# A change to a kernel

A Trainium2 kernel in Tile for eight cores. Each change is traced through the code before it is run; then its result is given, and at the end why.

## The inputs

From the reference program:

~~~python
kernel_name = 'mk_prb_d1_jaxref_r4_4adf6a'
~~~

The reference program's inputs, by name, type and shape, before any split over the cores:

~~~text
L0_attn_x: bfloat16 [1, 2048, 512]
L0_attn_x_q: bfloat16 [1, 1, 512]
L0_attn_x_k: bfloat16 [1, 1, 512]
L0_attn_x_v: bfloat16 [1, 1, 512]
L0_attn_Wq: bfloat16 [512, 512]
L0_attn_Wk: bfloat16 [512, 512]
L0_attn_Wv: bfloat16 [512, 512]
L0_attn_emb0: bfloat16 [1, 1, 512]
L0_attn_emb1: bfloat16 [1, 1, 512]
L0_ffn_Wr: bfloat16 [64, 512]
L0_ffn_router_bias: bfloat16 [64]
L0_ffn_affinity: bfloat16 [64, 4]
L0_ffn_te_W1: bfloat16 [256, 512]
L0_ffn_te_b1: bfloat16 [256]
L0_ffn_te_W2: bfloat16 [4, 256]
L0_ffn_te_b2: bfloat16 [4]
L0_ffn_Wg: bfloat16 [64, 512, 128]
L0_ffn_Wu: bfloat16 [64, 512, 128]
L0_ffn_Wd: bfloat16 [64, 128, 512]
L0_ffn_Sg: bfloat16 [2, 512, 512]
L0_ffn_Su: bfloat16 [2, 512, 512]
L0_ffn_Sd: bfloat16 [2, 512, 512]
~~~

## The kernel

This version passes the check below. Parts that the changes do not touch are left out, as marked.

~~~python
import numpy as np
import ml_dtypes
import concourse.bass as bass
from concourse import mybir
from concourse.kernels.custom_comms.mesh import (
    tile_mesh_allgather_device,
    tile_mesh_alltoall_device,
)
BF = mybir.dt.bfloat16
F32 = mybir.dt.float32
I32 = mybir.dt.int32
U32 = mybir.dt.uint32
ALU = mybir.AluOpType
ACTF = mybir.ActivationFunctionType
AX = mybir.AxisListType
ALL = [list(range(8))]
NT = 18
CAP = 288
NX = NT - 8
T = 2048
TH = 0.001
def input_shard_spec():
    return {"L0_attn_x": (None, ("core_a", "core_b", "hbm"), None)}
def kernel(tc, ins, outs):
# ... lines 25 to 30 left out
    rows = lambda a: np.tile(np.asarray(a, dtype=np.float64)[None, :], (128, 1))
# ... lines 32 to 44 left out
    def build(parts, dt):
        off, o = {}, 0
        for n, a in parts:
            off[n] = (o, a.shape[1])
            o += a.shape[1]
        return off, np.concatenate([a for _, a in parts], 1).astype(dt)
# ... lines 51 to 56 left out
    xn_own_d = nc.dram_tensor("xn_own_d", [256, 512], BF)
    ret_d = nc.dram_tensor("ret_d", [8 * CAP, 512], BF)
    xn_all_d = ret_d[0:T, :]
    rcv_d = nc.dram_tensor("rcv_d", [8 * CAP + 128, 512], BF)
    from contextlib import ExitStack
    with ExitStack() as st:
        cst = st.enter_context(tc.tile_pool(name="cst", bufs=1))
        wk = st.enter_context(tc.tile_pool(name="wk", bufs=2))
        ps = st.enter_context(tc.tile_pool(name="ps", bufs=1, space=bass.MemoryType.PSUM))
        def ps1(tag, shape, dt=F32):
            return ps.tile(list(shape), dt, tag=tag, bufs=2 if tag in "Sg" else 1, name="ps" + tag)
        def psS(shape=(128, 512), dt=F32):
            return ps1("S", shape, dt)
        turn = [0]
        def psR(shape=(128, 512), dt=F32):
            turn[0] += 1
            return ps1("Sg"[turn[0] % 2], shape, dt)
        ET = mybir.EngineType
        with tc.manual_schedule():
            def after(dma, ev):
                tc.add_manual_dep(getattr(dma, "ins", dma), getattr(ev, "ins", ev).name, mybir.DependencyInfo(mybir.DependencyClass.Sync, mybir.DependencyReason.DATA), reason="keep the DMA rings short")
            cbt = cst.tile(list(cb.shape), BF, name="cbt")
            cft = cst.tile(list(cf.shape), F32, name="cft")
            B = lambda n: cbt[:, offb[n][0]:offb[n][0] + offb[n][1]]
            C = lambda n: cft[:, offf[n][0]:offf[n][0] + offf[n][1]]
            xo = cst.tile([128, 2, 512], BF, name="xo")
            Wr_n = cst.tile([64, 512], BF, name="Wr_n")
            te1_n = cst.tile([128, 2, 512], BF, name="te1_n")
            te2_n = cst.tile([4, 256], BF, name="te2_n")
            aff = cst.tile([128, 64, 4], BF, name="aff")
            b1 = cst.tile([128, 2], BF, name="b1")
            b2 = cst.tile([128, 4], BF, name="b2")
            rb = cst.tile([128, 64], BF, name="rb")
            bef = cst.tile([1, 1024], BF, name="bef")
            ownm = cst.tile([128, 16], F32, name="ownm")
            mix = cst.tile([128, 3, 4], BF, name="mix")
            wn = {c: cst.tile([128, 4, 512], BF, name="wn" + c) for c in "qkv"}
            def load_wn(c):
                return nc.sync.dma_start(out=wn[c][:], in_=ins["L0_attn_W" + c][:, :].rearrange("(o p) d -> p o d", p=128))
            nc.sync.dma_start(out=xo[:], in_=x[0].rearrange("(i p) d -> p i d", p=128))
# ... lines 97 to 107 left out
            kbt = cst.tile([65, T], BF, name="kbt")
            qb = cst.tile([65, T], BF, name="qb")
            va = cst.tile([128, 16, 65], BF, name="va")
            zero = cst.tile([128, 512], BF, name="zero")
# ... lines 112 to 116 left out
            warm = cst.tile([1, 2], F32, name="warm")
            nc.gpsimd.memset(warm[:], 0.0)
            nc.scalar.activation(warm[:, 0:1], warm[:, 0:1], ACTF.Gelu)
            bs = cst.tile([128, 2, 6], F32, name="bs")
            mv = cst.tile([128, 2, 2], F32, name="mv")
# ... lines 122 to 125 left out
            rs = cst.tile([128, 2], F32, name="rs")
            ve = cst.tile([128, 2], F32, name="ve")
            nc.vector.tensor_scalar(ve[:], mv[:, :, 1], 1e-5, None, op0=ALU.add)
            mh = cst.tile([128, 2], F32, name="mh")
            nc.gpsimd.memset(mh[:], -0.5)
            nc.gpsimd.tensor_tensor(rs[:], ve[:], mh[:], op=ALU.pow)
            xn = cst.tile([128, 2, 512], BF, name="xn")
            for i in range(2):
                nc.vector.tensor_scalar(xn[:, i, :], xo[:, i, :], mv[:, i, 0:1], rs[:, i:i + 1], op0=ALU.subtract, op1=ALU.mult)
            xT = cst.tile([128, 4, 256], BF, name="xT")
# ... lines 136 to 143 left out
            WrT = cst.tile([128, 4, 64], BF, name="WrT")
            nc.vector.tensor_copy(WrT[:], pw[:])
            te1T = cst.tile([128, 4, 256], BF, name="te1T")
# ... lines 147 to 154 left out
            te2T = cst.tile([128, 2, 4], F32, name="te2T")
# ... lines 156 to 159 left out
                    nc.tensor.matmul(pm[:, k:k + 1], xn[:, i, k * 128:(k + 1) * 128], B("ones")[:, 0:1], start=(i == 0), stop=(i == 1))
            for k in range(4):
                nc.tensor.matmul(pm[:, 4 + k:5 + k], xn[:, 1, k * 128:(k + 1) * 128], identb[:, 127:128], start=True, stop=True)
            xms = cst.tile([128, 8], F32, name="xms")
            ev_xms = nc.vector.tensor_copy(xms[:], pm[:])
            xma = cst.tile([128, 8, 8], F32, name="xma")
# ... lines 166 to 171 left out
            emb = cst.tile([128, 2, 512], BF, name="emb")
            embh = cst.tile([128, 2, 64], BF, name="embh")
# ... lines 174 to 178 left out
            WgS = cst.tile([128, 2, 8, 4, 128], BF, name="WgS")
            WdS = cst.tile([128, 8, 512], BF, name="WdS")
            Sgu = cst.tile([128, 2, 2, 4, 512], BF, name="Sgu", tag="big0")
            Sg, Su = Sgu[:, 0], Sgu[:, 1]
            Sd = cst.tile([128, 2, 4, 512], BF, name="Sd")
            def load_w(w, h):
                nmn = ("Wg", "Wu")[w]
                return nc.sync.dma_start(out=WgS[:, w, h * 4:h * 4 + 4].rearrange("p e k f -> p e (k f)"), in_=ins["L0_ffn_" + nmn][bass.ds(pid * 8 + h * 4, 4), :, :].rearrange("e (p k) f -> p e (k f)", k=4))
            def load_d(h):
                return nc.sync.dma_start(out=WdS[:, h * 4:h * 4 + 4], in_=ins["L0_ffn_Wd"][bass.ds(pid * 8 + h * 4, 4), :, :].rearrange("e f d -> f e d"))
            def load_s(tl, nmn, i):
                return nc.sync.dma_start(out=tl[:, i], in_=ins["L0_ffn_" + nmn][i].rearrange("(k p) d -> p k d", p=128))
            tile_mesh_allgather_device(tc, xn_all_d, xn_own_d[:, :], replica_groups=ALL)
            xnT = cst.tile([128, 4, 257], BF, name="xnT")
# ... lines 193 to 197 left out
            mixf = cst.tile([128, 3, 4], F32, name="mixf")
            nc.vector.tensor_copy(mixf[:], mix[:])
            D = cst.tile([128, 4, 256], BF, name="D")
            inT = cst.tile([128, 3, 4, 256], BF, name="inT")
            def mixin(ci):
                for k in range(4):
                    nc.scalar.activation(inT[:, ci, k, :], D[:, k, :], ACTF.Copy, scale=mixf[:, ci, k:k + 1])
            def mixadd(ci):
                nc.vector.tensor_add(inT[:, ci, :, :], inT[:, ci, :, :], xnT[:, :, 1:257])
            wT = {c: cst.tile([128, 4, 512], BF, name=f"wT{c}") for c in "qkv"}
            def wtrans(c):
                for h in range(2):
                    ptw = psR((128, 2, 512), BF)
                    for k in range(2):
                        for o in range(4):
                            nc.tensor.transpose(ptw[:, k, o * 128:(o + 1) * 128], wn[c][:, o, (2 * h + k) * 128:(2 * h + k + 1) * 128], identb)
                    nc.scalar.copy(wT[c][:, 2 * h:2 * h + 2, :], ptw[:])
            pr = ps1("o", [128, 3, 64])
            for k in range(4):
                nc.tensor.matmul(pr[:, 2, :], B("ones"), WrT[:, k, :], start=(k == 0), stop=(k == 3))
# ... lines 218 to 220 left out
            cs = cst.tile([128, 64], F32, name="cs")
            nc.vector.tensor_copy(cs[:], pr[:, 2, :])
            Lraw = cst.tile([128, 2, 64], F32, name="Lraw")
            nm = cst.tile([128, 2], F32, name="nm")
            nc.vector.tensor_scalar(nm[:], mv[:, :, 0], -1.0, None, op0=ALU.mult)
            for i in range(2):
                tmp = wk.tile([128, 64], F32, name="tmpl")
                nc.vector.scalar_tensor_tensor(tmp[:], cs[:], nm[:, i:i + 1], pr[:, i, :], op0=ALU.mult, op1=ALU.add)
                nc.vector.tensor_scalar(Lraw[:, i, :], tmp[:], rs[:, i:i + 1], None, op0=ALU.mult)
            LBr = cst.tile([128, 2, 64], F32, name="LBr")
# ... lines 231 to 233 left out
            xmT = cst.tile([128, 4], F32, name="xmT")
            nc.vector.tensor_reduce(out=xmT[:], in_=xma[:, :, 0:4].rearrange("p r k -> p k r"), axis=AX.X, op=ALU.add)
            xmh = cst.tile([128, 2, 4], BF, name="xmh")
            nc.vector.tensor_copy(xmh[:, 0, :], xmT[:])
            nc.vector.tensor_sub(xmh[:, 1, :], xmT[:], xmh[:, 0, :])
            prv = cst.tile([128, 4, 8], F32, name="prv")
# ... lines 240 to 248 left out
            h1 = cst.tile([128, 2, 128], F32, name="h1")
# ... lines 250 to 252 left out
            for o in range(2):
                nc.tensor.matmul(pz[:], h1[:, o, :], te2T[:, o, :], start=(o == 0), stop=(o == 1))
            nc.scalar.activation(warm[:, 1:2], warm[:, 1:2], ACTF.Exp)
            z = cst.tile([128, 4], F32, name="z")
            ev_z = nc.vector.tensor_add(z[:], pz[:], b2[:])
            zm = cst.tile([128, 4], F32, name="zm")
            nc.vector.tensor_reduce(out=zm[:, 0:1], in_=z[:], axis=AX.X, op=ALU.max, negate=True)
            nc.scalar.activation(z[:], z[:], ACTF.Exp, bias=zm[:, 0:1], accum_out=zm[:, 1:2])
            mixin(0)
            wtrans("k")
# ... lines 263 to 265 left out
            dom = cst.tile([128, 64], F32, name="dom")
# ... lines 267 to 269 left out
            mixadd(0)
            after(load_wn("v"), ev_z)
            qks = cst.tile([128, 8, 256], BF, name="qks")
            qks4 = qks[:].rearrange("p (m two) t -> p two m t", two=2)
            def qk(ci, c, hs=None):
                for h in (range(2) if hs is None else hs):
                    pq = psR((128, 2, 256))
                    for m in range(2):
                        for k in range(4):
                            nc.tensor.matmul(pq[:, m, :], wT[c][:, k, (2 * h + m) * 128:(2 * h + m + 1) * 128], inT[:, ci, k, :], start=(k == 0), stop=(k == 3))
                    for two in range(2):
                        nc.scalar.copy(qks4[ci * 64:(ci + 1) * 64, two, 2 * h:2 * h + 2], pq[two * 64:(two + 1) * 64])
            qk(0, "q", (0,))
            LB = cst.tile([128, 2, 64], F32, name="LB")
            nc.vector.tensor_tensor(LB[:], LBr[:], bc2(dom[:]), op=ALU.add)
            v8 = cst.tile([128, 2, 8], F32, name="v8")
            rep = cst.tile([128, 2, 64], F32, name="rep")
            for i in range(2):
                nc.vector.max(v8[:, i, :], LB[:, i, :])
            nc.vector.memset(v8[:, :, 4:8], 3.0e38)
            for i in range(2):
                nc.vector.match_replace(out=rep[:, i, :], in_to_replace=v8[:, i, :], in_values=LB[:, i, :], imm_value=-3.0e38)
            M = cst.tile([128, 2, 64], BF, name="M")
            nc.vector.tensor_tensor(M[:], LB[:], rep[:], op=ALU.is_gt)
            pk = ps1("y", [128, 3, 64])
            for i in range(2):
                nc.tensor.matmul(pk[:, 0, :], B("ones"), M[:, i, :], start=(i == 0), stop=(i == 1))
            qk(0, "q", (1,))
            cown = cst.tile([1, 64], BF, name="cown")
            nc.vector.tensor_copy(cown[:], pk[0:1, 0, :])
            embm = cst.tile([128, 512], F32, name="embm")
            base = cst.tile([128, 2, 512], F32, name="base")
            cnt = cst.tile([1, 8, 64], BF, name="cnt")
            tile_mesh_allgather_device(tc, cnt[:], cown[:], "R p e -> S p R e", replica_groups=ALL)
            nc.gpsimd.tensor_tensor(embm[:], emb[:, 0, :], emb[:, 1, :], op=ALU.add)
            nc.gpsimd.tensor_scalar(embm[:], embm[:], 0.5, None, op0=ALU.mult)
            for i in range(2):
                nc.gpsimd.tensor_tensor(base[:, i, :], embm[:], xo[:, i, :], op=ALU.add)
            nc.tensor.matmul(pk[:, 1, :], B("ustr"), M[:, 0, :], start=True, stop=True)
            nc.tensor.matmul(pk[:, 2, :], B("ones"), M[:, 0, :], start=True, stop=False)
            nc.tensor.matmul(pk[:, 2, :], B("ustr"), M[:, 1, :], start=False, stop=True)
            pb = ps1("t", [128, 2, 64])
            inc = cst.tile([128, 2, 64], BF, name="inc")
            Mf = M[:].rearrange("p i e -> p (i e)")
            incf = inc[:].rearrange("p i e -> p (i e)")
            nc.vector.tensor_tensor_scan(incf, B("rm64"), Mf, 0.0, op0=ALU.mult, op1=ALU.add)
            rk = cst.tile([128, 3, 64], F32, name="rk")
            nc.vector.tensor_copy(rk[:], pk[:])
            nc.vector.tensor_mul(incf, incf, Mf)
            for w in range(2):
                for r in range(8):
                    nc.tensor.matmul(pb[:, w, :], B("ones")[0:1, :] if w else bef[:, r * 128:(r + 1) * 128], cnt[:, r, :], start=(r == 0), stop=(r == 7))
            mixadd(1)
            qk(1, "k")
            mixin(2)
            wtrans("v")
            A = cst.tile([128, 8, 256], BF, name="A", tag="te1T")
            tile_mesh_alltoall_device(tc, A[:], qks[:], "R p S t -> S p R t", replica_groups=ALL)
            loc = cst.tile([128, 64], F32, name="loc")
            nc.vector.tensor_tensor_scan(loc[:], B("rm8"), rk[:, 0, :], 0.0, op0=ALU.mult, op1=ALU.add)
            nc.vector.tensor_sub(loc[:], loc[:], rk[:, 0, :])
            Qp = cst.tile([128, 2, 64], F32, name="Qp")
            nc.vector.tensor_tensor(Qp[:], rk[:, 1:3, :], bc2(loc[:]), op=ALU.add)
            nc.vector.tensor_scalar(Qp[:], Qp[:], 511.0, -256.0, op0=ALU.min, op1=ALU.add)
            def pick(dst, src):
                for i in range(2):
                    for j in range(4):
                        junk = wk.tile([128, 64], F32, name="junk", bufs=4)
                        nc.vector.scalar_tensor_tensor(junk[:], inc[:, i, :], float(j + 1), src[:, i, :], op0=ALU.is_equal, op1=ALU.mult, accum_out=dst[:, i * 4 + j:i * 4 + j + 1])
            w8 = lambda n, dt=F32: cst.tile([128, 8], dt, name=n)
            nti = cst.tile([128, 2, 64], I32, name="nti")
# ... lines 341 to 343 left out
            ntx = cst.tile([128, 64], F32, name="ntx")
            nc.vector.tensor_scalar(ntx[:], nti[:, 1, :], -1.0, 0.0, op0=ALU.add, op1=ALU.max)
            gr = cst.tile([128, 2, 64], F32, name="gr")
            nc.vector.tensor_tensor(gr[:], rk[:, 1:3, :], bc2(pb[:, 0, :]), op=ALU.add)
            Xi = cst.tile([128, 64], F32, name="Xi")
            nc.vector.tensor_tensor_scan(Xi[:], B("rm8"), ntx[:], 0.0, op0=ALU.mult, op1=ALU.add)
            dd = cst.tile([128, 64], F32, name="dd")
# ... lines 351 to 353 left out
            tt = cst.tile([128, 2, 64], F32, name="tt")
            nc.vector.scalar_tensor_tensor(tt[:], gr[:], 128.0, bc2(dd[:]), op0=ALU.is_ge, op1=ALU.mult)
            nc.vector.tensor_tensor(gr[:], gr[:], bc2(C("b1c")), op=ALU.add)
            nc.vector.tensor_tensor(tt[:], tt[:], gr[:], op=ALU.add)
            nc.vector.scalar_tensor_tensor(tt[:], Qp[:], 65536.0, tt[:], op0=ALU.mult, op1=ALU.add)
            load_s(Su, "Su", 0)
            pj = w8("pj")
            pick(pj, tt)
            pji = cst.tile([128, 5, 8], I32, name="pji")
            nc.vector.tensor_copy(pji[:, 0, :], pj[:])
# ... lines 364 to 367 left out
            hl = cst.tile([128, 4, 8], F32, name="hl")
# ... lines 369 to 371 left out
            nc.vector.tensor_scalar(ovq[:], hl[:, 2, :], CAP - 256.0, 1.0e6, op0=ALU.is_ge, op1=ALU.mult)
            nc.vector.tensor_scalar(v1[:], hl[:, 2, :], 0.0, -2.0, op0=ALU.is_ge, op1=ALU.mult)
            nc.vector.tensor_add(hl[:, 0, :], hl[:, 0, :], ovq[:])
            nc.vector.scalar_tensor_tensor(v1[:], v1[:], 1.0, C("tl1"), op0=ALU.add, op1=ALU.mult)
            hb = cst.tile([128, 4, 8], BF, name="hb")
            nc.vector.tensor_copy(hb[:, 1, :], hl[:, 1, :])
            nc.vector.tensor_copy(hb[:, 2, :], v1[:])
            nc.vector.tensor_copy(hb[:, 3, :], v2)
            mixadd(2)
            vs = cst.tile([128, 2, 512], BF, name="vs", tag="xT")
            for i in range(2):
                pv_ = psR()
                for k in range(4):
                    nc.tensor.matmul(pv_[:], inT[:, 2, k, i * 128:(i + 1) * 128], wT["v"][:, k, :], start=(k == 0), stop=(k == 3))
                nc.scalar.activation(vs[:, i, :], pv_[:], ACTF.Tanh, scale=0.5)
            tile_mesh_alltoall_device(tc, va[:].rearrange("p (r i) f -> p r i f", i=2)[:, :, :, 0:64], vs[:], "R p i (S f) -> S p R i f", replica_groups=ALL)
            shg = cst.tile([128, 8, 256], BF, name="shg", tag="wTk")
            shu = cst.tile([128, 8, 2, 256], BF, name="shu")
            def shared_in(m):
                pg = psR((128, 2, 256))
                for w, tl in ((0, Sg), (1, Su)):
                    for k in range(4):
                        nc.tensor.matmul(pg[:, w, :], tl[:, m // 4, k, (m % 4) * 128:(m % 4 + 1) * 128], xnT[:, k, 1:257], start=(k == 0), stop=(k == 3))
                nc.scalar.activation(shg[:, m, :], pg[:, 0, :], ACTF.Tanh, scale=0.5)
                nc.scalar.copy(shu[:, m], pg[:])
            for m in range(4):
                shared_in(m)
            load_w(0, 0)
            after(load_w(1, 0), ev_hl)
            load_d(0)
            oh0 = cst.tile([128, 8, 128], BF, name="oh0", tag="D")
            oh = cst.tile([128, 2, 8, 128], BF, name="oh", tag="wnv")
            hoh = cst.tile([128, 8, 8 * NT], BF, name="hoh", tag="bef")
            ptb = ps1("o", [128, 2, 8 * NT])
            b8 = lambda ap, n: ap.unsqueeze(2).to_broadcast([128, 8, n])
            nc.vector.tensor_tensor(oh0[:], B("iota128").unsqueeze(1).to_broadcast([128, 8, 128]), b8(hb[:, 1, :], 128), op=ALU.is_equal)
            nc.vector.tensor_tensor(oh[:, 0], oh0[:], b8(hb[:, 2, :], 128), op=ALU.mult)
            nc.vector.tensor_tensor(oh[:, 1], oh0[:], b8(hb[:, 3, :], 128), op=ALU.mult)
            for c in range(8):
                (nc.gpsimd if c in (1, 3, 5) else nc.vector).tensor_scalar(hoh[:, c, :], C("iotahi"), hl[:, 0, c:c + 1], None, op0=ALU.is_equal)
            for w in range(2):
                for c in range(8):
                    nc.tensor.matmul(ptb[:, w, :], oh[:, w, c, :], hoh[:, c, :], start=(c == 0), stop=(c == 7))
            tb = cst.tile([128, 8, 2, NT], BF, name="tb")
            nc.vector.tensor_copy(tb[:].rearrange("p s w n -> p w s n"), ptb[:].rearrange("p w (s n) -> p w s n", s=8))
            rt = cst.tile([128, 8, 2, NT], BF, name="rt")
            tile_mesh_alltoall_device(tc, rt[:].rearrange("p r v n -> p r (v n)"), tb[:].rearrange("p s v n -> p s (v n)"), "R p S f -> S p R f", replica_groups=ALL)
            Af = A[:].rearrange("p r t -> p (r t)")
            hold = cst.tile([128, T], BF, name="hold", tag="wnq")
            up = cst.tile([128, T], BF, name="up", tag="wnk")
            nc.vector.tensor_scalar(hold[:], Af, -TH, -0.5, op0=ALU.is_ge, op1=ALU.add)
            nc.vector.tensor_scalar(up[:], Af, TH, -0.5, op0=ALU.is_gt, op1=ALU.add)
            Xo = cst.tile([128, 8, 8], F32, name="Xo")
            nc.vector.tensor_tensor(Xo[:], Xi[:].rearrange("p (c e) -> p e c", c=8), ownm[:, 0:8].unsqueeze(1).to_broadcast([128, 8, 8]), op=ALU.mult)
            Xow = w8("Xow")
            nc.vector.tensor_reduce(out=Xow[:], in_=Xo[:], axis=AX.X, op=ALU.add)
            tec = cst.tile([128, NX, 8], F32, name="tec")
            nc.vector.tensor_tensor(tec[:], C("iotx").unsqueeze(2).to_broadcast([128, NX, 8]), Xow[:].unsqueeze(1).to_broadcast([128, NX, 8]), op=ALU.is_ge)
            tef = cst.tile([128, NX], F32, name="tef")
            nc.vector.tensor_reduce(out=tef[:], in_=tec[:], axis=AX.X, op=ALU.add)
            tei = cst.tile([128, NX], I32, name="tei")
            nc.vector.tensor_scalar(tei[:], tef[:], 7.0, None, op0=ALU.min)
            wn_ = lambda n, dt=F32: cst.tile([128, NT], dt, name=n)
            nz = cst.tile([128, 8, NT], F32, name="nz")
            ev_nz = nc.vector.scalar_tensor_tensor(nz[:], rt[:, :, 0, :], 0.0, C("src256").unsqueeze(2).to_broadcast([128, 8, NT]), op0=ALU.not_equal, op1=ALU.mult)
            so, s1, s2, ab = wn_("so"), wn_("s1"), wn_("s2"), wn_("ab")
            nc.vector.tensor_reduce(out=so[:], in_=nz[:].rearrange("p r n -> p n r"), axis=AX.X, op=ALU.add)
            nc.vector.tensor_reduce(out=s1[:], in_=rt[:, :, 0, :].rearrange("p r n -> p n r"), axis=AX.X, op=ALU.add)
            nc.vector.scalar_tensor_tensor(ab[:], s1[:], -1.0, s1[:], op0=ALU.mult, op1=ALU.max)
            nc.vector.tensor_scalar(ab[:], ab[:], -1.0, 0.0, op0=ALU.add, op1=ALU.max)
            gidx, sidx = wn_("gidx", I32), wn_("sidx", I32)
            ev_g = nc.vector.tensor_tensor(gidx[:], ab[:], so[:], op=ALU.add)
            nc.vector.tensor_reduce(out=s2[:], in_=rt[:, :, 1, :].rearrange("p r n -> p n r"), axis=AX.X, op=ALU.add)
            nc.vector.scalar_tensor_tensor(s2[:], so[:], CAP / 256.0, s2[:], op0=ALU.mult, op1=ALU.add)
# ... lines 446 to 448 left out
            pad_ = wn_("pad_")
            nc.vector.tensor_scalar(pad_[:], s1[:], 0.0, 100000.0, op0=ALU.is_equal, op1=ALU.mult)
            nc.vector.tensor_add(sidx[:], s2[:], pad_[:])
            after(load_w(0, 1), ev_nz)
            xgs = []
            for s in range(NT):
                xg = cst.tile([128, 512], BF, name=f"xg{s}")
                ev = nc.gpsimd.indirect_dma_start(out=xg[:], out_offset=None, in_=ret_d[:, :], in_offset=bass.IndirectOffsetOnAxis(ap=gidx[:, s:s + 1], axis=0))
                xgs.append(xg)
                if s == 1:
                    after(load_w(1, 1), ev)
                if s == 3:
                    after(load_d(1), ev)
                if s in (7, 9):
                    after(load_s((Sg, Su)[s == 9], ("Sg", "Su")[s == 9], 1), ev)
                if s in (13, 15):
                    after(load_s(Sd, "Sd", s == 15), ev)
            bits = cst.tile([128, T], BF, name="bits", tag="inT")
            nc.vector.tensor_tensor_scan(bits[:], up[:], hold[:], -0.5, op0=ALU.max, op1=ALU.min)
            fst = {}
            def fT(s0, eng):
                pair = (s0, s0 + 1)
                ptx = ps1("t", [128, 2, 4, 128], BF)
                for b, s in enumerate(pair):
                    xgk = xgs[s][:].rearrange("s (p k) -> s k p", k=4)
                    for k in range(4):
                        nc.tensor.transpose(ptx[:, b, k, :], xgk[:, k, :], identb)
                xgT = wk.tile([128, 2, 4, 128], BF, name="xgT", bufs=2)
                eng(xgT[:, 0], ptx[:, 0])
                nc.scalar.copy(xgT[:, 1], ptx[:, 1])
                fst[s0] = xgT
            def fG(s0):
                pair = (s0, s0 + 1)
                xgT = fst[s0]
                pg = ps1("g", [128, 2, 2, 128])
                wdv = {}
                for b, s in enumerate(pair):
                    if s < 8:
                        wgv = lambda w, k: WgS[:, w, s, k, :]
                        wdv[s] = WdS[:, s, :]
                    else:
                        ev = nc.tensor.value_load(tei[0:1, s - 8:s - 7], min_val=0, max_val=7)
                        wgv = lambda w, k: WgS[:, w, bass.ds(ev, 1), k, :].rearrange("p a f -> p (a f)")
                        wdv[s] = WdS[:, bass.ds(ev, 1), :].rearrange("p a d -> p (a d)")
                    for w in range(2):
                        for k in range(4):
                            nc.tensor.matmul(pg[:, w, b, :], wgv(w, k), xgT[:, b, k, :], start=(k == 0), stop=(k == 3))
                th = wk.tile([128, 2, 128], F32, name="the", bufs=3)
                nc.scalar.activation(th[:], pg[:, 0], ACTF.Tanh, scale=0.5)
                fst[s0] = (pg, th, wdv)
            def fH(s0):
                pg, th, wdv = fst[s0]
                nc.vector.scalar_tensor_tensor(th[:], th[:], 1.0, pg[:, 0], op0=ALU.add, op1=ALU.mult)
                hT = wk.tile([128, 2, 128], BF, name="hT", bufs=3)
                nc.vector.tensor_tensor(hT[:], th[:], pg[:, 1], op=ALU.mult)
                fst[s0] = (hT, wdv)
            def fY(s0, eng):
                pair = (s0, s0 + 1)
                hT, wdv = fst[s0]
                py = ps1("y", [128, 2, 512])
                ye = wk.tile([128, 2, 512], BF, name="ye", bufs=3)
                for b, s in enumerate(pair):
                    nc.tensor.matmul(py[:, b, :], hT[:, b, :], wdv[s], start=True, stop=True)
                for b, s in enumerate(pair):
                    (nc.scalar.copy if b else eng)(ye[:, b, :], py[:, b, :])
                fst[s0] = ye
            def fS(s0):
                ye = fst[s0]
                for b, s in enumerate((s0, s0 + 1)):
                    ins_ = nc.gpsimd.indirect_dma_start(out=ret_d[:, :], out_offset=bass.IndirectOffsetOnAxis(ap=sidx[:, s:s + 1], axis=0), in_=ye[:, b, :], in_offset=None, bounds_check=8 * CAP - 1, oob_is_err=False)
                    ins_ = getattr(ins_, "ins", ins_)
                    if s:
                        tc.declare_no_dep(ins_, group="ret", reason="the slots of different tiles return to different rows")
                    tc.add_to_no_dep_group("ret", ins_)
            qt = qb[:].rearrange("p (g b i q) -> p g b i q", g=2, b=4, i=2)
            atts = [cst.tile([128, 8, 64], BF, name=f"att{i}") for i in range(2)]
            def score(i, g, jt):
                b0 = max(0, -((8 * g + i - jt) // 2))
                w = 512 - b0 * 128
                diag = 8 * g + 2 * b0 + i == jt
                pS = psS()
                nc.tensor.matmul(pS[:, 0:w], kbt[:, jt * 128:(jt + 1) * 128], qt[:, g, b0:4, i, :], start=True, stop=not diag)
                if diag:
                    nc.tensor.matmul(pS[:, 0:128], identb, B("neg"), start=False, stop=True)
                Pt = wk.tile([128, 512], BF, name="Pt", bufs=4)
                nc.scalar.activation(Pt[:, 0:w], pS[:, 0:w], ACTF.Exp, scale=4.0)
                return Pt, b0 * 128, w
            def value(i, g, jt, po, sc):
                Pt, lo, w = sc
                nc.tensor.matmul(po[:, lo:512], va[:, jt, :], Pt[:, 0:w], start=(jt == 0), stop=(jt == 8 * g + 6 + i))
            def norm_a(po):
                oT = wk.tile([65, 512], BF, name="oT")
                nc.vector.tensor_copy(oT[:], po[:])
                return oT
            def norm_b(i, g, oT):
                pot = psS((128, 4, 66), BF)
                for b in range(4):
                    nc.tensor.transpose(pot[:, b, 0:65], oT[:, b * 128:(b + 1) * 128], identb[0:65, 0:65])
                rd = wk.tile([128, 4], F32, name="rd")
                nc.vector.reciprocal(rd[:], pot[:, :, 64])
                nc.vector.tensor_scalar(rd[:], rd[:], 0.5, None, op0=ALU.mult)
                for b in range(4):
                    nc.vector.scalar_tensor_tensor(atts[i][:, g * 4 + b, :], pot[:, b, 0:64], rd[:, b:b + 1], dE[:], op0=ALU.mult, op1=ALU.mult)
# ... lines 552 to 574 left out
            def att_(n, i=0):
                for _ in range(n):
                    next(units[i], None)
            V_ = nc.vector.tensor_copy
            A_ = nc.scalar.copy
            fT(0, A_)
            fG(0)
            fT(2, A_)
            fH(0)
            nc.vector.tensor_copy(qb[0:64, :], bits[0:64, :])
            fG(2)
            fY(0, A_)
            fS(0)
            nc.vector.tensor_copy(kbt[0:64, :], bits[64:128, :])
            dE = cst.tile([128, 64], F32, name="dE")
            nc.vector.tensor_tensor(dE[:], embh[:, 1, :], embh[:, 0, :], op=ALU.subtract)
            for p in range(1, 9):
                s0 = 2 * p
                if p < 8:
                    fT(s0 + 2, V_)
                att_(1)
                fH(s0)
                if p < 8:
                    fG(s0 + 2)
                att_(1)
                fY(s0, V_)
                fS(s0)
                att_(1)
                if p == 2:
                    hm = cst.tile([128, 2, 8], I32, name="hm")
                    ovf = w8("ovf")
                    nc.vector.tensor_scalar(hm[:, 0, :], pji[:, 1, :], 63, None, op0=ALU.bitwise_and)
                    nc.vector.tensor_scalar(hm[:, 1, :], pji[:, 1, :], 6, None, op0=ALU.arith_shift_right)
                    nc.vector.tensor_scalar(ovf[:], hm[:, 0, :], float(NT), None, op0=ALU.is_ge)
                    nc.vector.tensor_tensor(ovf[:], ovf[:], ovq[:], op=ALU.max)
                    nc.vector.tensor_scalar(ovf[:], ovf[:], 1.0, None, op0=ALU.min)
                    am = cst.tile([128, 3], F32, name="am")
                    nc.vector.tensor_reduce(out=am[:, 0:1], in_=ovf[:], axis=AX.X, op=ALU.max)
                    nc.vector.tensor_reduce(out=am[:, 1:2], in_=bits[:], axis=AX.X, op=ALU.max, apply_absolute_value=True)
                    nc.vector.tensor_scalar(am[:, 1:2], am[:, 1:2], 0.5, 1.0, op0=ALU.is_le, op1=ALU.subtract)
                    bad = cst.tile([128, 1], BF, name="bad")
                    nc.vector.tensor_tensor(bad[:], am[:, 0:1], am[:, 1:2], op=ALU.subtract)
                    pbad = ps1("t", [1, 1])
                    nc.tensor.matmul(pbad[:], bad[:], B("ones")[:, 0:1], start=True, stop=True)
                    badi = cst.tile([1, 1], I32, name="badi")
                    nc.vector.tensor_scalar(badi[:], pbad[:], 0.0, None, op0=ALU.is_gt)
                if p == 4:
                    L = cst.tile([128, 2, 64], F32, name="L")
                    nc.vector.tensor_tensor(L[:], Lraw[:], bc2(dom[:]), op=ALU.add)
                    nmx = cst.tile([128, 2, 4], F32, name="nmx")
                    nc.vector.tensor_reduce(out=nmx[:, :, 0], in_=L[:], axis=AX.X, op=ALU.max, negate=True)
                    E = cst.tile([128, 2, 64], F32, name="E")
                    sE = cst.tile([128, 2, 64], F32, name="sE")
                    wj = w8("wj")
                    for i in range(2):
                        nc.scalar.activation(E[:, i, :], L[:, i, :], ACTF.Exp, bias=nmx[:, i, 0:1], accum_out=nmx[:, i, 1:2])
                        nc.vector.scalar_tensor_tensor(sE[:, i, :], E[:, i, :], 1.0, M[:, i, :], op0=ALU.mult, op1=ALU.mult, accum_out=nmx[:, i, 2:3])
                    pick(wj, sE)
                    nc.vector.scalar_tensor_tensor(nmx[:, :, 3], nmx[:, :, 1], 1e-8, nmx[:, :, 2], op0=ALU.mult, op1=ALU.add)
                    nc.vector.reciprocal(nmx[:, :, 3], nmx[:, :, 3])
                    nc.vector.tensor_scalar(nmx[:, :, 3], nmx[:, :, 3], 0.5, None, op0=ALU.mult)
                    nov, rrow = w8("nov"), w8("rrow")
                    nc.vector.scalar_tensor_tensor(rrow[:], hm[:, 1, :], float(CAP), hl[:, 2, :], op0=ALU.mult, op1=ALU.add)
                    nc.vector.tensor_scalar(rrow[:], rrow[:], 256.0, None, op0=ALU.add)
                    nc.vector.tensor_scalar(nov[:], ovf[:], -1.0, 1.0, op0=ALU.mult, op1=ALU.add)
                    for i in range(2):
                        nc.vector.scalar_tensor_tensor(wj[:, i * 4:i * 4 + 4], wj[:, i * 4:i * 4 + 4], nmx[:, i, 3:4], nov[:, i * 4:i * 4 + 4], op0=ALU.mult, op1=ALU.mult)
                    rri = w8("rri", I32)
                    nc.vector.scalar_tensor_tensor(rrow[:], ovf[:], 16384.0, rrow[:], op0=ALU.mult, op1=ALU.add)
                    nc.vector.tensor_scalar(rri[:], rrow[:], 8.0 * CAP, None, op0=ALU.min)
                if p == 6:
                    dg = cst.tile([128, 8, 128], BF, name="dg", tag="xn")
                    for c in range(8):
                        nc.vector.tensor_scalar(dg[:, c, :], identb, wj[:, c:c + 1], None, op0=ALU.mult)
            att_(100)
            bv = nc.values_load(badi[0:1, 0:1], engines=[ET.PE, ET.Activation, ET.DVE, ET.SP, ET.Pool], min_val=0, max_val=1)
            with tc.If(bv > 0):
                mx = cst.tile([128, 16, 4], F32, name="mx")
                nc.vector.memset(mx[:], -3.0e38)
                fbt = cst.tile([128, 1792], BF, name="fbt", tag="wnq")
                ml = cst.tile([128, 16, 65], BF, name="ml", tag="qks")
# ... lines 656 to 668 left out
                mx1 = cst.tile([128, 16], F32, name="mx1")
# ... lines 670 to 680 left out
                fL = cst.tile([128, 2, 64], F32, name="fL")
                fE = cst.tile([128, 2, 64], F32, name="fE")
                fn = cst.tile([128, 2, 4], F32, name="fn")
                fo = cst.tile([128, 2, 64], F32, name="fo")
# ... lines 685 to 698 left out
                ft = cst.tile([128, 256], F32, name="ft")
# ... lines 700 to 716 left out
            for c in range(8):
                rg = cst.tile([128, 512], BF, name=f"rg{c}", tag=f"xg{c}")
                nc.gpsimd.indirect_dma_start(out=rg[:], out_offset=None, in_=rcv_d[:, :], in_offset=bass.IndirectOffsetOnAxis(ap=rri[:, c:c + 1], axis=0))
                rgs.append(rg)
            atr = [cst.tile([128, 8, 64], BF, name=f"atr{i}") for i in range(2)]
            def a2a(i):
                tile_mesh_alltoall_device(tc, atr[i][:], atts[i][:], "R p S f -> S p R f", replica_groups=ALL)
# ... lines 724 to 726 left out
            hsT = cst.tile([128, 8, 256], BF, name="hsT", tag="wTq")
# ... lines 728 to 730 left out
            ga = cst.tile([128, 2, 8, 512], BF, name="ga", tag="big0")
            def shared_out(i):
                py = ps1("t", [128, 512])
                for m in range(8):
                    nc.tensor.matmul(py[:], hsT[:, m, i * 128:(i + 1) * 128], Sd[:, m // 4, m % 4, :], start=(m == 0), stop=(m == 7))
                nc.vector.scalar_tensor_tensor(base[:, i, :], py[:], 0.5, base[:, i, :], op0=ALU.mult, op1=ALU.add)
            def combine(i):
                pf = ps1("y", [128, 512])
                for j in range(4):
                    c = i * 4 + j
                    nc.tensor.matmul(pf[:], dg[:, c, :], rgs[c][:], start=(j == 0), stop=(j == 3))
                nc.vector.tensor_add(base[:, i, :], base[:, i, :], pf[:])
            def final(i):
                fin = cst.tile([128, 512], BF, name=f"fin{i}")
                nc.vector.tensor_add(fin[:], base[:, i, :], atr[i][:].rearrange("p r f -> p (r f)"))
                tile_mesh_allgather_device(tc, ga[:, i], fin[:], "R p d -> S p R d", replica_groups=ALL)
                nc.sync.dma_start(out=out[0].rearrange("(r i p) d -> p i r d", p=128, i=2)[:, i], in_=ga[:, i])
# ... lines 748 to 759 left out
~~~

## The check

Each version is built for the chip and then run in the instruction-level simulator with its race detector on. The run must end, and the outputs must be finite and agree with the reference within bounds. A version can fail by a data race, a semaphore race, a deadlock, NaN or inf, wrong values, a read of memory that it has not written, or a refusal by the build. The simulator fills memory that was never written with NaN and refuses most reads of bytes that still belong to an earlier tile. Tile gives a tile its slot at its first write; tiles of one tag take their slots in the order in which the code first writes them, while other ready work may be reordered; a deadlock over slots is found when the kernel is built. The race detector takes semaphore waits and drains, with what follows from them, as order. Queue order serves between TensorE's matmuls and transposes, except in the row-tile case below; on another engine it does not order a compute instruction's write after an earlier compute instruction's read, whatever the distance. It also counts as data races, when nothing orders them, two engines on one PSUM bank and 32-partition quadrant, reads included; two matmuls from different row tiles of one tiling mode into one bank and quadrant; and two Pool instructions in which different Q7 cores both read or both write the same 16 partitions, the cores being counted from each operand's start partition. A wait on an engine's compute instruction covers its earlier compute instructions. Most reads of SBUF or PSUM bytes last written under another tensor's name are refused, padding included.

## Change 1, to the kernel above

~~~diff
--- before.py
+++ after.py
@@ -259,7 +259,6 @@
             nc.vector.tensor_reduce(out=zm[:, 0:1], in_=z[:], axis=AX.X, op=ALU.max, negate=True)
             nc.scalar.activation(z[:], z[:], ACTF.Exp, bias=zm[:, 0:1], accum_out=zm[:, 1:2])
             mixin(0)
-            wtrans("k")
             mixin(1)
             nc.vector.reciprocal(zm[:, 2:3], zm[:, 1:2])
             nc.vector.tensor_scalar(z[:], z[:], zm[:, 2:3], 0.5, op0=ALU.mult, op1=ALU.mult)
@@ -267,8 +266,6 @@
             nc.vector.tensor_scalar(dom[:], aff[:, :, 0], z[:, 0:1], None, op0=ALU.mult)
             for n in range(1, 4):
                 nc.vector.scalar_tensor_tensor(dom[:], aff[:, :, n], z[:, n:n + 1], dom[:], op0=ALU.mult, op1=ALU.add)
-            mixadd(0)
-            after(load_wn("v"), ev_z)
             qks = cst.tile([128, 8, 256], BF, name="qks")
             qks4 = qks[:].rearrange("p (m two) t -> p two m t", two=2)
             def qk(ci, c, hs=None):
@@ -279,7 +276,6 @@
                             nc.tensor.matmul(pq[:, m, :], wT[c][:, k, (2 * h + m) * 128:(2 * h + m + 1) * 128], inT[:, ci, k, :], start=(k == 0), stop=(k == 3))
                     for two in range(2):
                         nc.scalar.copy(qks4[ci * 64:(ci + 1) * 64, two, 2 * h:2 * h + 2], pq[two * 64:(two + 1) * 64])
-            qk(0, "q", (0,))
             LB = cst.tile([128, 2, 64], F32, name="LB")
             nc.vector.tensor_tensor(LB[:], LBr[:], bc2(dom[:]), op=ALU.add)
             v8 = cst.tile([128, 2, 8], F32, name="v8")
@@ -294,9 +290,9 @@
             pk = ps1("y", [128, 3, 64])
             for i in range(2):
                 nc.tensor.matmul(pk[:, 0, :], B("ones"), M[:, i, :], start=(i == 0), stop=(i == 1))
-            qk(0, "q", (1,))
             cown = cst.tile([1, 64], BF, name="cown")
-            nc.vector.tensor_copy(cown[:], pk[0:1, 0, :])
+            nc.scalar.copy(cown[:], pk[0:1, 0, :])
+            mixadd(0)
             embm = cst.tile([128, 512], F32, name="embm")
             base = cst.tile([128, 2, 512], F32, name="base")
             cnt = cst.tile([1, 8, 64], BF, name="cnt")
@@ -316,13 +312,15 @@
             rk = cst.tile([128, 3, 64], F32, name="rk")
             nc.vector.tensor_copy(rk[:], pk[:])
             nc.vector.tensor_mul(incf, incf, Mf)
+            mixadd(1)
+            qk(0, "q", (0,))
             for w in range(2):
                 for r in range(8):
                     nc.tensor.matmul(pb[:, w, :], B("ones")[0:1, :] if w else bef[:, r * 128:(r + 1) * 128], cnt[:, r, :], start=(r == 0), stop=(r == 7))
-            mixadd(1)
+            qk(0, "q", (1,))
+            wtrans("k")
             qk(1, "k")
             mixin(2)
-            wtrans("v")
             A = cst.tile([128, 8, 256], BF, name="A", tag="te1T")
             tile_mesh_alltoall_device(tc, A[:], qks[:], "R p S t -> S p R t", replica_groups=ALL)
             loc = cst.tile([128, 64], F32, name="loc")
@@ -357,6 +355,7 @@
             nc.vector.tensor_tensor(tt[:], tt[:], gr[:], op=ALU.add)
             nc.vector.scalar_tensor_tensor(tt[:], Qp[:], 65536.0, tt[:], op0=ALU.mult, op1=ALU.add)
             load_s(Su, "Su", 0)
+            load_wn("v")
             pj = w8("pj")
             pick(pj, tt)
             pji = cst.tile([128, 5, 8], I32, name="pji")
@@ -377,14 +376,6 @@
             nc.vector.tensor_copy(hb[:, 1, :], hl[:, 1, :])
             nc.vector.tensor_copy(hb[:, 2, :], v1[:])
             nc.vector.tensor_copy(hb[:, 3, :], v2)
-            mixadd(2)
-            vs = cst.tile([128, 2, 512], BF, name="vs", tag="xT")
-            for i in range(2):
-                pv_ = psR()
-                for k in range(4):
-                    nc.tensor.matmul(pv_[:], inT[:, 2, k, i * 128:(i + 1) * 128], wT["v"][:, k, :], start=(k == 0), stop=(k == 3))
-                nc.scalar.activation(vs[:, i, :], pv_[:], ACTF.Tanh, scale=0.5)
-            tile_mesh_alltoall_device(tc, va[:].rearrange("p (r i) f -> p r i f", i=2)[:, :, :, 0:64], vs[:], "R p i (S f) -> S p R i f", replica_groups=ALL)
             shg = cst.tile([128, 8, 256], BF, name="shg", tag="wTk")
             shu = cst.tile([128, 8, 2, 256], BF, name="shu")
             def shared_in(m):
@@ -399,28 +390,17 @@
             load_w(0, 0)
             after(load_w(1, 0), ev_hl)
             load_d(0)
+            load_w(0, 1)
             oh0 = cst.tile([128, 8, 128], BF, name="oh0", tag="D")
-            oh = cst.tile([128, 2, 8, 128], BF, name="oh", tag="wnv")
+            oh = cst.tile([128, 2, 8, 128], BF, name="oh")
             hoh = cst.tile([128, 8, 8 * NT], BF, name="hoh", tag="bef")
             ptb = ps1("o", [128, 2, 8 * NT])
             b8 = lambda ap, n: ap.unsqueeze(2).to_broadcast([128, 8, n])
             nc.vector.tensor_tensor(oh0[:], B("iota128").unsqueeze(1).to_broadcast([128, 8, 128]), b8(hb[:, 1, :], 128), op=ALU.is_equal)
             nc.vector.tensor_tensor(oh[:, 0], oh0[:], b8(hb[:, 2, :], 128), op=ALU.mult)
+            for c in range(8):
+                nc.vector.tensor_scalar(hoh[:, c, :], C("iotahi"), hl[:, 0, c:c + 1], None, op0=ALU.is_equal)
             nc.vector.tensor_tensor(oh[:, 1], oh0[:], b8(hb[:, 3, :], 128), op=ALU.mult)
-            for c in range(8):
-                (nc.gpsimd if c in (1, 3, 5) else nc.vector).tensor_scalar(hoh[:, c, :], C("iotahi"), hl[:, 0, c:c + 1], None, op0=ALU.is_equal)
-            for w in range(2):
-                for c in range(8):
-                    nc.tensor.matmul(ptb[:, w, :], oh[:, w, c, :], hoh[:, c, :], start=(c == 0), stop=(c == 7))
-            tb = cst.tile([128, 8, 2, NT], BF, name="tb")
-            nc.vector.tensor_copy(tb[:].rearrange("p s w n -> p w s n"), ptb[:].rearrange("p w (s n) -> p w s n", s=8))
-            rt = cst.tile([128, 8, 2, NT], BF, name="rt")
-            tile_mesh_alltoall_device(tc, rt[:].rearrange("p r v n -> p r (v n)"), tb[:].rearrange("p s v n -> p s (v n)"), "R p S f -> S p R f", replica_groups=ALL)
-            Af = A[:].rearrange("p r t -> p (r t)")
-            hold = cst.tile([128, T], BF, name="hold", tag="wnq")
-            up = cst.tile([128, T], BF, name="up", tag="wnk")
-            nc.vector.tensor_scalar(hold[:], Af, -TH, -0.5, op0=ALU.is_ge, op1=ALU.add)
-            nc.vector.tensor_scalar(up[:], Af, TH, -0.5, op0=ALU.is_gt, op1=ALU.add)
             Xo = cst.tile([128, 8, 8], F32, name="Xo")
             nc.vector.tensor_tensor(Xo[:], Xi[:].rearrange("p (c e) -> p e c", c=8), ownm[:, 0:8].unsqueeze(1).to_broadcast([128, 8, 8]), op=ALU.mult)
             Xow = w8("Xow")
@@ -431,6 +411,15 @@
             nc.vector.tensor_reduce(out=tef[:], in_=tec[:], axis=AX.X, op=ALU.add)
             tei = cst.tile([128, NX], I32, name="tei")
             nc.vector.tensor_scalar(tei[:], tef[:], 7.0, None, op0=ALU.min)
+            for w in range(2):
+                for c in range(8):
+                    nc.tensor.matmul(ptb[:, w, :], oh[:, w, c, :], hoh[:, c, :], start=(c == 0), stop=(c == 7))
+            xev = [nc.tensor.value_load(tei[0:1, n:n + 1], min_val=0, max_val=7) for n in range(NX)]
+            wtrans("v")
+            tb = cst.tile([128, 8, 2, NT], BF, name="tb")
+            nc.vector.tensor_copy(tb[:].rearrange("p s w n -> p w s n"), ptb[:].rearrange("p w (s n) -> p w s n", s=8))
+            rt = cst.tile([128, 8, 2, NT], BF, name="rt")
+            tile_mesh_alltoall_device(tc, rt[:].rearrange("p r v n -> p r (v n)"), tb[:].rearrange("p s v n -> p s (v n)"), "R p S f -> S p R f", replica_groups=ALL)
             wn_ = lambda n, dt=F32: cst.tile([128, NT], dt, name=n)
             nz = cst.tile([128, 8, NT], F32, name="nz")
             ev_nz = nc.vector.scalar_tensor_tensor(nz[:], rt[:, :, 0, :], 0.0, C("src256").unsqueeze(2).to_broadcast([128, 8, NT]), op0=ALU.not_equal, op1=ALU.mult)
@@ -441,6 +430,33 @@
             nc.vector.tensor_scalar(ab[:], ab[:], -1.0, 0.0, op0=ALU.add, op1=ALU.max)
             gidx, sidx = wn_("gidx", I32), wn_("sidx", I32)
             ev_g = nc.vector.tensor_tensor(gidx[:], ab[:], so[:], op=ALU.add)
+            after(load_w(1, 1), ev_nz)
+            load_d(1)
+            mixadd(2)
+            vs = cst.tile([128, 2, 512], BF, name="vs", tag="xT")
+            for i in range(2):
+                pv_ = psR()
+                for k in range(4):
+                    nc.tensor.matmul(pv_[:], inT[:, 2, k, i * 128:(i + 1) * 128], wT["v"][:, k, :], start=(k == 0), stop=(k == 3))
+                nc.scalar.activation(vs[:, i, :], pv_[:], ACTF.Tanh, scale=0.5)
+            Af = A[:].rearrange("p r t -> p (r t)")
+            hold = cst.tile([128, T], BF, name="hold", tag="wnq")
+            up = cst.tile([128, T], BF, name="up", tag="wnk")
+            nc.vector.tensor_scalar(hold[:], Af, -TH, -0.5, op0=ALU.is_ge, op1=ALU.add)
+            nc.vector.tensor_scalar(up[:], Af, TH, -0.5, op0=ALU.is_gt, op1=ALU.add)
+            xgs = []
+            for s in range(NT):
+                xg = cst.tile([128, 512], BF, name=f"xg{s}")
+                ev = nc.gpsimd.indirect_dma_start(out=xg[:], out_offset=None, in_=ret_d[:, :], in_offset=bass.IndirectOffsetOnAxis(ap=gidx[:, s:s + 1], axis=0))
+                xgs.append(xg)
+                if s == 7:
+                    tile_mesh_alltoall_device(tc, va[:].rearrange("p (r i) f -> p r i f", i=2)[:, :, :, 0:64], vs[:], "R p i (S f) -> S p R i f", replica_groups=ALL)
+                if s in (7, 9):
+                    after(load_s((Sg, Su)[s == 9], ("Sg", "Su")[s == 9], 1), ev)
+                if s in (13, 15):
+                    after(load_s(Sd, "Sd", s == 15), ev)
+            bits = cst.tile([128, T], BF, name="bits", tag="inT")
+            nc.vector.tensor_tensor_scan(bits[:], up[:], hold[:], -0.5, op0=ALU.max, op1=ALU.min)
             nc.vector.tensor_reduce(out=s2[:], in_=rt[:, :, 1, :].rearrange("p r n -> p n r"), axis=AX.X, op=ALU.add)
             nc.vector.scalar_tensor_tensor(s2[:], so[:], CAP / 256.0, s2[:], op0=ALU.mult, op1=ALU.add)
             neg_ = wn_("neg_")
@@ -449,22 +465,6 @@
             pad_ = wn_("pad_")
             nc.vector.tensor_scalar(pad_[:], s1[:], 0.0, 100000.0, op0=ALU.is_equal, op1=ALU.mult)
             nc.vector.tensor_add(sidx[:], s2[:], pad_[:])
-            after(load_w(0, 1), ev_nz)
-            xgs = []
-            for s in range(NT):
-                xg = cst.tile([128, 512], BF, name=f"xg{s}")
-                ev = nc.gpsimd.indirect_dma_start(out=xg[:], out_offset=None, in_=ret_d[:, :], in_offset=bass.IndirectOffsetOnAxis(ap=gidx[:, s:s + 1], axis=0))
-                xgs.append(xg)
-                if s == 1:
-                    after(load_w(1, 1), ev)
-                if s == 3:
-                    after(load_d(1), ev)
-                if s in (7, 9):
-                    after(load_s((Sg, Su)[s == 9], ("Sg", "Su")[s == 9], 1), ev)
-                if s in (13, 15):
-                    after(load_s(Sd, "Sd", s == 15), ev)
-            bits = cst.tile([128, T], BF, name="bits", tag="inT")
-            nc.vector.tensor_tensor_scan(bits[:], up[:], hold[:], -0.5, op0=ALU.max, op1=ALU.min)
             fst = {}
             def fT(s0, eng):
                 pair = (s0, s0 + 1)
@@ -487,7 +487,7 @@
                         wgv = lambda w, k: WgS[:, w, s, k, :]
                         wdv[s] = WdS[:, s, :]
                     else:
-                        ev = nc.tensor.value_load(tei[0:1, s - 8:s - 7], min_val=0, max_val=7)
+                        ev = xev[s - 8]
                         wgv = lambda w, k: WgS[:, w, bass.ds(ev, 1), k, :].rearrange("p a f -> p (a f)")
                         wdv[s] = WdS[:, bass.ds(ev, 1), :].rearrange("p a d -> p (a d)")
                     for w in range(2):
@@ -578,29 +578,30 @@
             V_ = nc.vector.tensor_copy
             A_ = nc.scalar.copy
             fT(0, A_)
+            nc.vector.tensor_copy(qb[0:64, :], bits[0:64, :])
             fG(0)
             fT(2, A_)
             fH(0)
-            nc.vector.tensor_copy(qb[0:64, :], bits[0:64, :])
-            fG(2)
-            fY(0, A_)
-            fS(0)
             nc.vector.tensor_copy(kbt[0:64, :], bits[64:128, :])
             dE = cst.tile([128, 64], F32, name="dE")
             nc.vector.tensor_tensor(dE[:], embh[:, 1, :], embh[:, 0, :], op=ALU.subtract)
-            for p in range(1, 9):
-                s0 = 2 * p
-                if p < 8:
-                    fT(s0 + 2, V_)
+            am = cst.tile([128, 6], F32, name="am")
+            for k in range(9):
+                s0 = 2 * k
+                if k < 7:
+                    fT(s0 + 4, V_)
                 att_(1)
-                fH(s0)
-                if p < 8:
+                if k < 8:
                     fG(s0 + 2)
                 att_(1)
                 fY(s0, V_)
                 fS(s0)
+                if k < 8:
+                    fH(s0 + 2)
                 att_(1)
-                if p == 2:
+                if k < 4:
+                    nc.vector.tensor_reduce(out=am[:, 2 + k:3 + k], in_=bits[:, k * 512:(k + 1) * 512], axis=AX.X, op=ALU.max, apply_absolute_value=True)
+                if k == 0:
                     hm = cst.tile([128, 2, 8], I32, name="hm")
                     ovf = w8("ovf")
                     nc.vector.tensor_scalar(hm[:, 0, :], pji[:, 1, :], 63, None, op0=ALU.bitwise_and)
@@ -608,17 +609,7 @@
                     nc.vector.tensor_scalar(ovf[:], hm[:, 0, :], float(NT), None, op0=ALU.is_ge)
                     nc.vector.tensor_tensor(ovf[:], ovf[:], ovq[:], op=ALU.max)
                     nc.vector.tensor_scalar(ovf[:], ovf[:], 1.0, None, op0=ALU.min)
-                    am = cst.tile([128, 3], F32, name="am")
-                    nc.vector.tensor_reduce(out=am[:, 0:1], in_=ovf[:], axis=AX.X, op=ALU.max)
-                    nc.vector.tensor_reduce(out=am[:, 1:2], in_=bits[:], axis=AX.X, op=ALU.max, apply_absolute_value=True)
-                    nc.vector.tensor_scalar(am[:, 1:2], am[:, 1:2], 0.5, 1.0, op0=ALU.is_le, op1=ALU.subtract)
-                    bad = cst.tile([128, 1], BF, name="bad")
-                    nc.vector.tensor_tensor(bad[:], am[:, 0:1], am[:, 1:2], op=ALU.subtract)
-                    pbad = ps1("t", [1, 1])
-                    nc.tensor.matmul(pbad[:], bad[:], B("ones")[:, 0:1], start=True, stop=True)
-                    badi = cst.tile([1, 1], I32, name="badi")
-                    nc.vector.tensor_scalar(badi[:], pbad[:], 0.0, None, op0=ALU.is_gt)
-                if p == 4:
+                if k == 3:
                     L = cst.tile([128, 2, 64], F32, name="L")
                     nc.vector.tensor_tensor(L[:], Lraw[:], bc2(dom[:]), op=ALU.add)
                     nmx = cst.tile([128, 2, 4], F32, name="nmx")
@@ -629,7 +620,22 @@
                     for i in range(2):
                         nc.scalar.activation(E[:, i, :], L[:, i, :], ACTF.Exp, bias=nmx[:, i, 0:1], accum_out=nmx[:, i, 1:2])
                         nc.vector.scalar_tensor_tensor(sE[:, i, :], E[:, i, :], 1.0, M[:, i, :], op0=ALU.mult, op1=ALU.mult, accum_out=nmx[:, i, 2:3])
-                    pick(wj, sE)
+                if k in (4, 5):
+                    i = k - 4
+                    for j in range(4):
+                        junk = wk.tile([128, 64], F32, name="junk", bufs=4)
+                        nc.vector.scalar_tensor_tensor(junk[:], inc[:, i, :], float(j + 1), sE[:, i, :], op0=ALU.is_equal, op1=ALU.mult, accum_out=wj[:, i * 4 + j:i * 4 + j + 1])
+                if k == 4:
+                    nc.vector.tensor_reduce(out=am[:, 0:1], in_=ovf[:], axis=AX.X, op=ALU.max)
+                    nc.vector.tensor_reduce(out=am[:, 1:2], in_=am[:, 2:6], axis=AX.X, op=ALU.max)
+                    nc.vector.tensor_scalar(am[:, 1:2], am[:, 1:2], 0.5, 1.0, op0=ALU.is_le, op1=ALU.subtract)
+                    bad = cst.tile([128, 1], BF, name="bad")
+                    nc.vector.tensor_tensor(bad[:], am[:, 0:1], am[:, 1:2], op=ALU.subtract)
+                    pbad = ps1("t", [1, 1])
+                    nc.tensor.matmul(pbad[:], bad[:], B("ones")[:, 0:1], start=True, stop=True)
+                    badi = cst.tile([1, 1], I32, name="badi")
+                    nc.vector.tensor_scalar(badi[:], pbad[:], 0.0, None, op0=ALU.is_gt)
+                if k == 6:
                     nc.vector.scalar_tensor_tensor(nmx[:, :, 3], nmx[:, :, 1], 1e-8, nmx[:, :, 2], op0=ALU.mult, op1=ALU.add)
                     nc.vector.reciprocal(nmx[:, :, 3], nmx[:, :, 3])
                     nc.vector.tensor_scalar(nmx[:, :, 3], nmx[:, :, 3], 0.5, None, op0=ALU.mult)
@@ -642,7 +648,7 @@
                     rri = w8("rri", I32)
                     nc.vector.scalar_tensor_tensor(rrow[:], ovf[:], 16384.0, rrow[:], op0=ALU.mult, op1=ALU.add)
                     nc.vector.tensor_scalar(rri[:], rrow[:], 8.0 * CAP, None, op0=ALU.min)
-                if p == 6:
+                if k == 7:
                     dg = cst.tile([128, 8, 128], BF, name="dg", tag="xn")
                     for c in range(8):
                         nc.vector.tensor_scalar(dg[:, c, :], identb, wj[:, c:c + 1], None, op0=ALU.mult)
~~~

### Trace

1. Hunks in order.
 - `wtrans("k")`, `mixadd(0)`, `load_wn("v")` and `qk(0,"q",...)` leave their early places (`inT`, `wT`, `qks`, PSUM tags "S"/"g").
 - `cown` is copied by ScalarE instead of VectorE (PSUM tag "y"), and `mixadd(0)` follows it.
 - `mixadd(1)`, `qk(0,"q")` and `wtrans("k")` go around the `pb` matmuls.
 - `load_wn("v")` is issued after `load_s(Su, "Su", 0)` and loses its `after`.
 - The `vs` block and the `va` exchange move behind `rt`. The exchange now sits inside the gather loop at `s == 7`.
 - `load_w(0, 1)` and `load_d(1)` lose their waits.
 - `oh` loses `tag="wnv"`, and `hoh` is wholly on VectorE.
 - Ten `value_load`s become `xev`.
 - `hold`, `up`, the gathers and `bits` move; `sidx` is computed after them.
 - The expert pipeline becomes `for k in range(9)`; `am` is `[128, 6]`; the `pick` and `bad` work is split over trips.

2. q/k path. Does every reader keep its writer ahead? `mixin(0)` and `mixin(1)` write `inT[:, 0..1]`; `mixadd(0)` follows `cown` and `mixadd(1)` follows the `incf` product. `qk(0, "q", (0,))` comes after both, and half (1,) after `pb`. `wtrans("k")` precedes `qk(1, "k")`. All halves of `qks` are written before `tile_mesh_alltoall_device(tc, A[:], qks[:], ...)`. The `wtrans("q")` call is in left-out lines; no hunk touches it, and `qk(0,"q")` only moves later. This closes.

3. `nc.scalar.copy(cown[:], pk[0:1, 0, :])`. ScalarE may read PSUM, and the output is bf16 in SBUF. The counts are at most 256, exact in bf16. The following `matmul(pk[:, 1, :], ...)` shares the bank: could it collide with the copy? It is one tile, and Tile serializes two engines on one bank of one tensor. The later `start=True` clears written-bits, not data, as the Trainium skill's page on PSUM says. `rk` still reads correct sums, because group 0 is finished.

4. Tag reuse, by first writes.
 - `up` (tag "wnk") is written after `wtrans("k")`, the last reader of `wn["k"]`. `hold` (tag "wnq") is later than before.
 - `shg` (tag "wTk") is first written by `shared_in(0)`, after `qk(1, "k")`.
 - `oh0` (tag "D") follows `mixin(2)`, the last printed reader of `D`.
 - `hoh` (tag "bef") follows the `pb` matmuls that read `bef`.
 - `bits` (tag "inT") is the dangerous one, since `vs` moved later and reads `inT[:, 2]`. The `vs` matmuls stand before the gather loop, and `tensor_tensor_scan(bits[:], ...)` after it.
 - `oh` no longer overlays `wn["v"]`. That is needed, because `wtrans("v")` now follows the `ptb` matmuls that read `oh`.
 No inversion appears.

5. Space. `oh` is 2*8*128*2 = 4096 bytes per partition, formerly inside "wnv". `am` grows by 12 bytes. A rough addition, which misses some of the printed tiles, gives about 195 KiB with `oh` against about 208 KiB usable. Left-out tiles keep this from being a full total, so it remains a small risk and not a finding.

6. v path and queue order. `load_wn("v")` writes `wn["v"]`, nobody reads it earlier, and `wtrans("v")` waits on it. Could Pool block for ever at `s == 7`? The exchange needs `vs`. That needs ScalarE's Tanh, TensorE's matmuls, `wT["v"]`, and VectorE's `mixadd(2)`. VectorE reaches `mixadd(2)` after `ev_g`, which needs `rt`, whose exchange is issued before the gathers. TensorE order is `ptb`, `xev`, `wtrans("v")`, `vs`. `xev` waits on `tei`, which comes from `Xo`, `Xow`, `tec` and `tef`, none using `rt` or a later matmul. Nothing in the chain waits on gathers 8 to 17. Every core runs A, rt, va in the same order. `load_w(1, 1)` holds the sync queue for `ev_nz`, but `rt` is already issued by then. No cycle.

7. Loads without `after`. `load_w(0, 1)` writes `WgS[:, 0, 4:8]` and `load_d(1)` writes `WdS[:, 4:8]`; both are untouched before, and the `fG`/`fY` matmuls wait by data. The stated reason was "keep the DMA rings short", not a hazard. The Trainium skill's limit of 65,535 descriptors counts per engine within one DMA, and no DMA changes shape.

8. `xev`. `tei[0:1, n:n + 1]` runs n = 0..9 in a width of NX = 10. `fG` uses `xev[s - 8]`, s = 8..17, so indices 0..9. The same ten values existed before; they now live longer, together. Is the register file enough? Ten values plus a few address registers is modest, but the printed lines state no limit. It stays a small build risk.

9. Pipeline by hand. Prologue: `fT(0)`, `fG(0)`, `fT(2)`, `fH(0)`.
 - k=0: `fT(4)`, `fG(2)`, `fY(0)`, `fS(0)`, `fH(2)`.
 - k=4: `fT(12)`, `fG(10)`, `fY(8)`, `fH(10)`.
 - k=6: `fT(16)`, `fG(14)`, `fY(12)`, `fH(14)`.
 - k=7: `fG(16)`, `fY(14)`, `fH(16)`. k=8: `fY(16)`, `fS(16)`.
 Each `fst` entry holds the form its consumer unpacks. `xgT` has two slots: `fT(4)` takes the slot of `fT(0)`, whose reader `fG(0)` is earlier; `fT(6)` at k=1 takes that of `fT(2)`, read by `fG(2)` at k=0. Tag "g" has two slots: `fG(4)` finds `pg(0)` freed by `fH(0)`. "t" is single: each `ptx` is copied within `fT`. `py` on "y" is drained in `fY`. `the`, `hT` and `ye` have three slots, with at most two live.

10. Attention. `qb`, `kbt` and `dE` are written before the first `att_(1)`, and `va` is exchanged in the gather loop. The units are left out; the printed helpers use "S", and their order is only interleaved differently: 27 single steps, then `att_(100)`. A `va` read waits on the collective.

11. `am`. Columns 2..5 are written at k = 0..3 from `bits[:, k * 512:(k + 1) * 512]`, covering 2048 exactly. At k=4 columns 2:6 reduce into 1:2 with no overlap. `ovf` is from k=0. `pbad` on "t" follows the drained `fT(12)`, and `fT(14)` waits for `badi`. `badi` is written before `values_load`.

12. Routing weights. `sE` and `wj` are created at k=3; rows i=0 and 1 are picked at k=4 and 5 with the same `junk` tag and `bufs=4`; `wj` is scaled at k=6 using `hm` and `ovf`; `dg` (tag "xn") is built at k=7. `rri` precedes the `rg` gathers.

13. Scatter against gather on `ret_d`: `sidx` is ready before `fS(0)`, and the gathers all precede `fS(0)` in code. The no-dep group holds only scatters, so each scatter still waits on the gathers.

14. Weighing. No certain fault was found. The residual risks are SBUF room for `oh` (step 5), live registers (step 8) and the unseen attention units. The riskiest new access is the late read of `inT[:, 2]` by the `vs` matmuls, closed by `bits` being first written after them. Forecast: the version passes.

Verdict before the run: it passes the check (chance of passing: 77 in 100).

### Result

The version passed the check.

## Why change 1 passed

A near version deadlocked:

~~~text
concourse.bass_interp.DeadlockException: Deadlock detected!
Tile oh_604 (needed by I-608, InstTensorTensor from kernel.py::400) is waiting for a slot of tag 'wnv' of pool 'cst' (bufs=1); all of that tag's slots are held by wnv_122.
If the tiles on a line above must be live at the same time, raise bufs= for their tag or give some of them another tag.
Core 0, ins I-609, InstTensorScalarPtr from kernel.py::402 deadlocked waiting for instruction I-608, InstTensorTensor from kernel.py::400 to start in instruction I-609
Core 0, ins I-610, InstTensorScalarPtr from kernel.py::402 deadlocked waiting for instruction I-609, InstTensorScalarPtr from kernel.py::402 to start in instruction I-610
[cut]
~~~

From that version to this one:

~~~diff
--- before.py
+++ after.py
@@ -393,5 +393,5 @@
             load_w(0, 1)
             oh0 = cst.tile([128, 8, 128], BF, name="oh0", tag="D")
-            oh = cst.tile([128, 2, 8, 128], BF, name="oh", tag="wnv")
+            oh = cst.tile([128, 2, 8, 128], BF, name="oh")
             hoh = cst.tile([128, 8, 8 * NT], BF, name="hoh", tag="bef")
             ptb = ps1("o", [128, 2, 8 * NT])
~~~

The place that could most easily break is the slot that `oh` used to share with `wn["v"]`. In the kernel before the change, `wtrans("v")` stood after `mixin(2)`, well ahead of `oh`. The last reads of `wn["v"]` therefore stood on TensorE ahead of the `ptb` matmuls and did not depend on `oh`, so `tag="wnv"` was safe there.

The change moves `wtrans("v")` behind the `ptb` matmuls, and these read `oh`. Keeping the tag would make `oh` wait for `wn["v"]` to be released. That release needs `wtrans("v")`, which stands on TensorE behind matmuls that need `oh`.

The near version shows this: `Tile oh_604 (needed by I-608 ...) is waiting for a slot of tag 'wnv'`, held by `wnv_122` with `bufs=1`; I-609 then waits for I-608. The message names the slot and its holder. The return leg through `ptb` and `wtrans("v")` is not in the part of the message shown. The printed code supplies it: on TensorE the `ptb` matmuls, which read `oh`, stand before `wtrans("v")`, which reads `wn["v"]`.

The only differing line, `oh = cst.tile([128, 2, 8, 128], BF, name="oh")`, gives `oh` its own slot for 2*8*128*2 = 4096 bytes per partition. The rule, from the message and the code: a one-slot tag passes on only after the holder's last access, which must not depend on the new tile. Tile stops at build, so no program of the near version reached a chip.

The trace in hindsight. The forecast was right. Step 4 decided it: it noted that `oh` no longer overlays `wn["v"]` and that this is needed because `wtrans("v")` follows the `ptb` matmuls, which the near version's deadlock confirms. No step on which the forecast rests is false. Step 12 has a slip: `wj` is scaled by `nmx` and by `nov`, which comes from `ovf`; `hm` enters only through `ovf`, and its direct use at k=6 is in `rrow`. Step 5's "about 195 KiB" is too low, since the tiles whose sizes are printed add up to about 199 KiB; its 4096 and 12 bytes are right, and the build settles that the space suffices. The pass also settles step 8's doubt over ten live values. Steps 2 and 10 rested partly on left-out lines (the `wtrans("q")` call, the attention units). Steps 8, 9 and 10 recount: ten `xev` values, two "g" slots, 27 single `att_` steps.

To carry over. When a change moves a tile's last reader later, check every tile that reuses its one-slot tag: the new tile's first write must not stand before that reader in a chain the reader itself waits on, and otherwise keep the reader ahead, raise `bufs=` for the tag or give the tile another tag.
